# A change to a kernel

A Trainium2 kernel in raw Bass. Each change is traced through the code before it is run; then its result is given, and at the end why.

## The inputs

From the reference program:

~~~python
kernel_name = 'mk_xattn_ffn_d2_seqx_r8_4cc5ed'
~~~

The reference program's inputs, by name, type and shape:

~~~text
x: float32 [32, 128, 128]
ctx_1024: float32 [32, 128, 128]
mask_BxSxS2_ik1: int32 [32, 128, 128]
L0_xattn_Wq: float32 [128, 128]
L0_xattn_Wk: float32 [128, 128]
L0_xattn_Wv: float32 [128, 128]
L0_xattn_Wo: float32 [128, 128]
L0_ffn_W1: float32 [512, 128]
L0_ffn_b1: float32 [512]
L0_ffn_W2: float32 [128, 512]
L0_ffn_b2: float32 [128]
L1_xattn_Wq: float32 [128, 128]
L1_xattn_bq: float32 [128]
L1_xattn_Wk: float32 [32, 128]
L1_xattn_bk: float32 [32]
L1_xattn_Wv: float32 [32, 128]
L1_xattn_bv: float32 [32]
L1_xattn_Wo: float32 [128, 128]
L1_xattn_bo: float32 [128]
L1_xattn_ln_g: float32 [128]
L1_xattn_ln_b: float32 [128]
L1_ffn_wg_red: float32 [16, 128]
L1_ffn_wg: float32 [8, 16]
L1_ffn_w1: float32 [8, 128, 512]
L1_ffn_b1: float32 [8, 512]
L1_ffn_w2: float32 [8, 512, 128]
L1_ffn_b2: float32 [8, 128]
~~~

## The kernel

This version passes the check below. Parts that the changes do not touch are left out, as marked.

~~~python
# ... lines 1 to 4 stand in the diff
ALU = mybir.AluOpType
ACT = mybir.ActivationFunctionType
AX = mybir.AxisListType
F32 = mybir.dt.float32
BF16 = mybir.dt.bfloat16
F16 = mybir.dt.float16
I32 = mybir.dt.int32
B, S, D = 32, 128, 128
HEADS, DK = 16, 8
KV1 = 4
FF = 512
FC = FF // 128
EXPERTS, GATE = 8, 16
QUARTERS = 4
HQ = HEADS // QUARTERS
PAIR = 2 * S
PAIRS = B // 2
BODY = 6
AHEAD = 8
START = -4
# ... lines 25 to 39 left out
RW = 2 * D + 4
SCORE_AT, TOKEN_AT = 2 * D, 2 * D + 1
# ... lines 42 to 46 left out
BIG_ROUND = 12582912.0
def build(nc, a, out):
    ctx = ExitStack()
    with ctx:
        def sb(name, shape, dt=F32):
            return ctx.enter_context(nc.sbuf_tensor(name, shape, dt))
        sems = {}
        def sem(name):
            if name not in sems:
                sems[name] = ctx.enter_context(nc.semaphore(name))
            return sems[name]
        def count(value):
            return max(value, 0) if isinstance(value, int) else value
        SCORE = ctx.enter_context(nc.psum_tensor("score", [128, 2, 512], F32))
        SCORET = ctx.enter_context(nc.psum_tensor("scoreT", [128, 2, 512], F32))
        bank = [SCORE[:, 0, :], SCORE[:, 1, :], SCORET[:, 0, :], SCORET[:, 1, :]]
        bank += [ctx.enter_context(nc.psum_tensor(f"bank{i}", [128, 512], F32)) for i in range(4, 8)]
        PVOUT = bank[4]
        MAXT = bank[7][:, 256:320].bitcast(BF16)
        XNT, VAL = bank[5][:, 0:PAIR], bank[5][:, PAIR:2 * PAIR]
# ... lines 67 to 72 stand in the diff
        eyeb = sb("eyeb", [128, 128], BF16)
        ones = sb("ones", [128, 128])
        warm = sb("warm", [128, 1])
        negI = sb("negI", [128, 128], BF16)
        upper = sb("upper", [128, 128], BF16)
# ... lines 78 to 83 left out
        W1O = sb("W1O", [128, 128])
        W1G = sb("W1G", [128, 128])
        lnb = sb("lnb", [128, 128])
        cols = sb("cols", [128, 8])
        rowsb = sb("rowsb", [128, 3, 128])
        F1 = sb("F1", [128, FF])
# ... lines 90 to 93 left out
        wgr = sb("wgr", [EXPERTS, GATE])
        M1 = sb("M1", [128, EXPERTS, FF])
# ... lines 96 to 104 left out
        powers = sb("powers", [128, 9])
# ... lines 106 to 111 left out
        rest = [sb(f"rest{i}", [128, PAIR]) for i in range(2)]
# ... lines 113 to 134 left out
        qred = sb("qred", [128, 2])
        qgam = sb("qgam", [128, 2])
# ... lines 137 to 156 left out
        wgn = sb("wgn", [EXPERTS, 3])
        wgs = sb("wgs", [EXPERTS, 2, GATE])
# ... lines 159 to 174 left out
        nothing = blank[:, 0, 0:PAIR // 2].bitcast(BF16)
# ... lines 176 to 181 left out
        before = sb("before", [128, 128], BF16)
# ... lines 183 to 218 left out
        def body_loop(eng, step, first=-AHEAD, before=None):
            for t in range(first, BODY):
                run(step, t)
            with eng.Fori(1, NB) as i:
                body["i"] = i
                for j in range(BODY):
                    step(i * BODY + j, j)
            for t in range(NB * BODY, B + 3):
                if before and t in before:
                    before[t]()
                run(step, t)
        def every_pair(step):
            for p in range(PAIRS):
                step(p, p % 2)
        def pair_loop(eng, step):
            for p in range(2):
                step(p, p)
            with eng.Fori(1, (PAIRS - EARLY) // 2) as i:
                for b in range(2):
                    step(i * 2 + b, b)
            for p in range(PAIRS - EARLY, PAIRS):
                step(p, p % 2)
# ... lines 241 to 263 left out
        def _(sp):
            def load_x_chunk(c):
                w = B // X_CHUNKS
                sp.dma_start(X[:, c * w:(c + 1) * w, :], xd[:, c * w:(c + 1) * w, :]).then_inc(sem(f"x_loaded{c}"), 16)
# ... lines 268 to 330 left out
            body_loop(sp, step, START)
# ... lines 332 to 334 left out
            sp.dma_start(rows_d[0:DUMMIES * 128, 0:2 * D].rearrange("(n p) w -> p n w", p=128),
                         zero.unsqueeze(1).broadcast_to([128, DUMMIES, 2 * D])).then_inc(sem("rows_blank"), 16)
            sp.dma_start(rows_d[0:DUMMIES * 128, 2 * D:RW], a["tails"][0:DUMMIES * 128]).then_inc(sem("rows_blank"), 16)
            sp.dma_start(blank[:, :, 2 * D:RW], a["tails"][DUMMIES * 128:].rearrange("(e p) w -> p e w", p=128)
                         ).then_inc(sem("tails_loaded"), 16)
            body_loop(sp, attention(1))
# ... lines 341 to 347 left out
            def load_xn(j, r, row):
                sp.wait_ge(sem("b_transposed"), count(j - TURNS + 1))
                sp.dma_start(XA[r], rows_d[bass.ds(row, 128), 0:D]).then_inc(sem(f"xa_loaded{r}"), 16)
            def load_x(j, r, row):
                sp.wait_ge(sem("b_y_ready"), count(j - TURNS + 1))
                sp.wait_ge(sem("b_numbered"), count(j - TURNS + 1))
                sp.dma_start(XB[r], rows_d[bass.ds(row, 128), D:RW]).then_inc(sem(f"xb_loaded{r}"), 16)
# ... lines 355 to 366 left out
                if not isinstance(j, int) or 0 <= j + 1 < BLOCKS:
                    load_x(j + 1, (r + 1) % TURNS, rows[(r + 1) % TURNS])
            block_loop(sp, step, -TURNS, BLOCKS)
        @block.tensor
# ... lines 371 to 380 stand in the diff
                m = n_kv * DK
                NORM = (2, 4)[L]
                WQ, WK, WV, WO = ((W0[:, 0, :], W0[:, 2, :], W0[:, 4, :], W0[:, 5, :]) if L == 0 else
                                  (W1Q[:], W1K[:], W1V[:], W1O[:]))
# ... lines 385 to 435 left out
                def scores(t, half, k):
# ... lines 437 to 444 left out
                    pe.wait_ge(sem("maxima"), count(2 * (t + T0) + half))
# ... lines 446 to 456 left out
                def scoresT(t, half, k):
# ... lines 458 to 462 left out
                    pe.wait_ge(sem("exp_done"), count(2 * (t + T0) + half))
# ... lines 464 to 484 left out
                def pv(t, half, k):
# ... lines 486 to 490 left out
                    pe.wait_ge(sem("exp_done"), 2 * (t + T0) + half + 1)
# ... lines 492 to 510 left out
                def max_transpose(t):
                    pe.wait_ge(sem("attn_added"), count((t + T0) - 3))
# ... lines 513 to 552 left out
            def ffn(early):
                def transposes(p, b):
                    if is_pair(p):
                        pe.wait_ge(sem("f_xn_ready"), 2 * p + 2)
                        pe.wait_ge(sem("f_xnT_ready"), count(p - 1))
                        for h in range(2):
                            mm = nc.tensor.transpose(bank[b][:, h * S:(h + 1) * S], fxn[:, b, h, :], eye[:])
                        mm.then_inc(sem("f_transposed"), 1)
                def up(p, b):
                    if is_pair(p):
                        pe.wait_ge(sem("f_xnT_ready"), p + 1)
                        for c in range(FC):
                            if c % 2 == 0:
                                pe.wait_ge(sem("f_relu"), count(FC * (p - 1) + c + 2))
                            mm = nc.tensor.matmul(bank[2 + c // 2][:, c % 2 * PAIR:(c % 2 + 1) * PAIR], F1[:, c * 128:(c + 1) * 128],
                                                  fxnT[:, b, :], start=True, stop=True)
                            if c % 2 == 1:
                                mm.then_inc(sem("f_up"), 1)
                def down(p, b):
                    pe.wait_ge(sem("f_relu"), FC * (p + 1))
                    for h in range(2):
                        pe.wait_ge(sem("f_added"), count(2 * p + h - 1))
                        for c in range(FC):
                            mm = nc.tensor.matmul(bank[(4, 7)[h]][:, 0:128], hT[:, b, c, h * S:(h + 1) * S], F2[:, c, :],
                                                  start=(c == 0), stop=(c == FC - 1))
                        mm.then_inc(sem("f_down"), 1)
                def step(p, b):
                    transposes(p + 2, b)
# ... lines 581 to 594 stand in the diff
                    pe.wait_ge(sem("m_xn_dve"), 3 * (g + 1))
                    pe.wait_ge(sem("m_xn_act"), g + 1)
                    pe.wait_ge(sem("m_xT_ready"), count(g - 1))
                    for h in range(4):
                        mm = nc.tensor.transpose(bank[g % 2][:, h * S:(h + 1) * S], XR[:, 4 * g + h, 0:D], eye[:])
                    mm.then_inc(sem("m_transposed"), 1)
                def reduced(g):
                    pe.wait_ge(sem("m_xT_ready"), g + 1)
                    pe.wait_ge(sem("m_reduced_read"), count(g - 1))
                    nc.tensor.matmul(bank[2 + g % 2][0:GATE, :], WG[:], mxT[g % 2], start=True, stop=True
                                     ).then_inc(sem("m_reduced"), 1)
                def logits(g):
                    pe.wait_ge(sem("m_reduced_read"), g + 1)
                    pe.wait_ge(sem("logits_centred"), count(g - 1))
                    for h in range(4):
                        mm = nc.tensor.matmul(bank[4 + g % 2][:, h * EXPERTS:(h + 1) * EXPERTS],
                                              xrT[g % 2][:, h * S:(h + 1) * S], wgT[:], start=True, stop=True)
                    mm.then_inc(sem("m_logits"), 1)
                def ranks(g):
                    pe.wait_ge(sem("chosen_ready"), g + 1)
                    pe.wait_ge(sem("ranks_read"), count(g - 1))
                    o = bank[6 + g % 2][:, 0:4 * EXPERTS]
# ... lines 617 to 639 left out
                nc.tensor.matmul(bank[6][:, 0:EXPERTS], onesb[:], sums[:, G - 1, :], start=True, stop=True).then_inc(sem("counted"), 1)
            def experts():
                def step(j, r, turn):
                    n1, n2 = (r + 1) % TURNS, (r + 2) % TURNS
                    if not isinstance(j, int) or j + 2 < BLOCKS:
                        pe.wait_ge(sem(f"xa_loaded{n2}"), 16 * (turn + (r + 2) // TURNS))
                        pe.wait_ge(sem("b_xT_ready"), count(j + 2))
                        nc.tensor.transpose(bank[0][:, 0:128], XA[n2], eye[:]).then_inc(sem("b_transposed"), 1)
                    if not isinstance(j, int) or 0 <= j + 1 < BLOCKS:
# ... lines 649 to 651 left out
                        for c in range(FC):
                            mm = nc.tensor.matmul(bank[1 + n1][:, c * 128:(c + 1) * 128], W1e[n1][:, c * 128:(c + 1) * 128], bxT[n1],
                                                  start=True, stop=True)
                        mm.then_inc(sem("b_up"), 1)
                    if not isinstance(j, int) or 0 <= j < BLOCKS:
                        e = pe.value_load(expert[0:1, bass.ds(j, 1)], min_val=0, max_val=EXPERTS - 1)
                        pe.wait_ge(sem("b_y_ready"), count(j + 1 - TURNS))
                        nc.tensor.matmul(bank[4 + r][:, 0:D], thrice[:], bpieces[:, bass.ds(e, 1), :].rearrange("p o n -> p (o n)"),
                                         start=True, stop=False)
                        pe.wait_ge(sem("b_gelu"), count(j + 1))
                        for c in range(FC):
                            mm = nc.tensor.matmul(bank[4 + r][:, 0:D], bhT[r][:, c * 128:(c + 1) * 128],
                                                  M2[:, bass.ds(e, 1), c:c + 1, :].rearrange("p o c n -> p (o c n)"),
                                                  start=False, stop=(c == FC - 1))
                        mm.then_inc(sem("b_down"), 1)
                pe.wait_ge(sem("biases_cut"), 1)
                block_loop(pe, step, -2, BLOCKS)
            step = attention(0)
# ... lines 670 to 683 stand in the diff
            body_loop(pe, early, EARLY - AHEAD)
            gate()
            experts()
        @block.scalar
        def _(act):
            act.wait_ge(sem("ones_set"), 1)
            nc.scalar.activation(warm[:], ones[:, 0:1], ACT.Exp).then_inc(sem("warm"), 1)
            def attention(L):
                T0, P0 = L * B, L * PAIRS
                def evac_xnT(k):
                    p = pair(k)
                    if is_pair(p):
                        act.wait_ge(sem("xn_transposed"), p + P0 + 1)
                        act.wait_ge(sem("q_projected"), count(p + P0))
                        nc.scalar.copy(xnT[:], XNT).then_inc(sem("xnT_ready"), 1)
# ... lines 699 to 725 left out
                def exps(t, half):
                    if is_batch(t):
                        act.wait_ge(sem("scoresT_ready"), 2 * (t + T0) + half + 1)
                        act.wait_ge(sem("pv_done"), count(2 * (t + T0) + half - 1))
                        nc.scalar.activation(P32[:, half * 2:half * 2 + 2, :], SCORET[:], ACT.Exp, scale=SCALE).then_inc(sem("exp_done"), 1)
# ... lines 731 to 747 left out
                def normalise(k):
                    p = pair(k)
                    if is_pair(p):
                        if L == 0:
                            group = next(g for g, (_, end) in enumerate(GROUPS) if 2 * p < end) if isinstance(p, int) else len(GROUPS) - 1
                            act.wait_ge(sem("shifted0"), 2 * group + 2)
                        else:
                            act.wait_ge(sem("shifted1"), p + 1)
                        act.wait_ge(sem("xn_transposed"), count(p + P0))
                        for i in range(2):
                            x = X[:, 2 * p + i, :] if isinstance(p, int) else X[:, bass.ds(p * 2 + i, 1), :].rearrange("p o d -> p (o d)")
                            at = slice(2 * p + i, 2 * p + i + 1) if isinstance(p, int) else bass.ds(p * 2 + i, 1)
                            nc.scalar.activation(xn[:, i, :], x, ACT.Identity, bias=xsh[:, at], scale=xrs[:, at]
                                                 ).then_inc(sem("xn_ready"), 1)
                def step(t, j):
# ... lines 763 to 778 left out
                    if j % 2 == 0:
                        normalise(j + 8)
                    else:
                        evac_xnT(j + 7)
                return step
            def ffn(early):
                def evac_xnT(p, b):
                    if is_pair(p):
                        act.wait_ge(sem("f_transposed"), p + 1)
                        act.wait_ge(sem("f_up"), count(2 * (p - 1)))
                        nc.scalar.copy(fxnT[:, b, :], bank[b][:, 0:PAIR]).then_inc(sem("f_xnT_ready"), 1)
                def relus(p, b):
                    if is_pair(p):
                        for c in range(FC):
                            act.wait_ge(sem("f_up"), 2 * p + c // 2 + 1)
                            act.wait_ge(sem("f_down"), count(2 * (p - 1)))
                            nc.scalar.activation(hT[:, b, c, :], bank[2 + c // 2][:, c % 2 * PAIR:(c % 2 + 1) * PAIR], ACT.Relu,
                                                 bias=F1b[:, c:c + 1]).then_inc(sem("f_relu"), 1)
                def step(p, b):
# ... lines 798 to 807 stand in the diff
                    t = 4 * g + 3
                    nc.scalar.activation(XR[:, t, 0:D], X[:, t, :], ACT.Identity, bias=mshift[:, t:t + 1], scale=mrstd[:, t:t + 1]
                                         ).then_inc(sem("m_xn_act"), 1)
                act.wait_ge(sem("m_shifted"), 1)
                normalise(0)
                for g in range(G + 4):
# ... lines 814 to 817 left out
                    if g + 1 < G:
                        normalise(g + 1)
                    if g < G:
                        act.wait_ge(sem("m_transposed"), g + 1)
                        act.wait_ge(sem("m_reduced"), count(g - 1))
                        nc.scalar.copy(mxT[g % 2], bank[g % 2][:]).then_inc(sem("m_xT_ready"), 1)
                    if 1 <= g <= G:
                        act.wait_ge(sem("m_reduced"), g)
                        act.wait_ge(sem("m_logits"), count(g - 2))
                        nc.scalar.copy(xrT[(g - 1) % 2][:], bank[2 + (g - 1) % 2][0:GATE, :]).then_inc(sem("m_reduced_read"), 1)
            def experts():
                def step(j, r, turn):
                    n1, n2 = (r + 1) % TURNS, (r + 2) % TURNS
                    if not isinstance(j, int) or j + 2 < BLOCKS:
                        act.wait_ge(sem("b_transposed"), count(j + 3))
                        nc.scalar.copy(bxT[n2], bank[0][:, 0:128]).then_inc(sem("b_xT_ready"), 1)
                    if not isinstance(j, int) or 0 <= j + 1 < BLOCKS:
                        act.wait_ge(sem("b_up"), count(j + 2))
                        for c in range(FC):
                            ins = nc.scalar.activation(bhT[n1][:, c * 128:(c + 1) * 128], bank[1 + n1][:, c * 128:(c + 1) * 128],
                                                       ACT.Gelu, bias=b1e[n1][:, c:c + 1])
                        ins.then_inc(sem("b_gelu"), 1)
                nc.scalar.activation(warm[:], ones[:, 0:1], ACT.Gelu).then_inc(sem("warm"), 1)
                block_loop(act, step, -2, BLOCKS)
            step = attention(0)
# ... lines 843 to 851 stand in the diff
        @block.gpsimd
        def _(pool):
            nc.gpsimd.memset(powers[:, 0:4], -0.5).then_inc(sem("powers_set"), 1)
            nc.gpsimd.memset(powers[:, 4:5], 0.5).then_inc(sem("powers_set"), 1)
            nc.gpsimd.memset(powers[:, 5:9], LN_EPS).then_inc(sem("powers_set"), 1)
# ... lines 857 to 862 left out
            def rstd_of(name, index, n, mv_, rs_, depth=1):
                pool.wait_ge(sem(name + "_stats"), count(2 * n * (index + 1)))
                pool.wait_ge(sem(name), count(n * (index + 1 - depth)))
                nc.gpsimd.tensor_tensor(rs_, mv_[:, :, 1:2].rearrange("p n o -> p (n o)"), powers[:, 5:5 + n], ALU.add).then_inc(sem(name + "_rstd"), 1)
                pool.wait_ge(sem(name + "_rstd"), 2 * index + 1)
                nc.gpsimd.tensor_tensor(rs_, rs_, powers[:, 0:n], ALU.pow).then_inc(sem(name + "_rstd"), 1)
            def x_shift(name, tiles, n, index):
                nc.gpsimd.tensor_tensor(xrs[:, tiles], xmv[:, tiles, 1], powers[:, 5:6].broadcast_to([128, n]), ALU.add
                                        ).then_inc(sem(name + "_rstd"), 1)
                pool.wait_ge(sem(name + "_rstd"), 3 * index + 1)
                nc.gpsimd.tensor_tensor(xrs[:, tiles], xrs[:, tiles], powers[:, 0:1].broadcast_to([128, n]), ALU.pow
                                        ).then_inc(sem(name + "_rstd"), 1)
                pool.wait_ge(sem(name + "_rstd"), 3 * index + 2)
                nc.gpsimd.tensor_tensor(xsh[:, tiles], xmv[:, tiles, 0], xrs[:, tiles], ALU.mult).then_inc(sem(name + "_rstd"), 1)
                pool.wait_ge(sem(name + "_rstd"), 3 * index + 3)
                nc.gpsimd.tensor_tensor(xsh[:, tiles], zero[:, 0:n], xsh[:, tiles], ALU.subtract).then_inc(sem(name), 2)
# ... lines 879 to 882 left out
            def attention(L):
                T0, P0 = L * B, L * PAIRS
                def whole(k, which):
                    p = pair(k)
                    if is_pair(p):
# ... lines 888 to 890 left out
                        nc.gpsimd.tensor_tensor(full[which][:], rotA[which][:], rotB[which][:], ALU.add).then_inc(sem(f"{nm}_full"), 1)
                def cut(k, which):
                    p = pair(k)
                    if is_pair(p):
                        nm = "qk"[which]
                        m = 128 if L == 0 or which == 0 else KV1 * DK
                        h, f, r, pc = (piece[which][0:m, 0, :], full[which][0:m, :], rest[which][0:m, :], piece[which])
                        pool.wait_ge(sem(f"{nm}_high"), p + P0 + 1)
                        nc.gpsimd.tensor_tensor(pc[0:m, 1, :], f, h, ALU.subtract).then_inc(sem(f"{nm}_pieces"), 1)
                        nc.gpsimd.tensor_tensor(r, f, h, ALU.subtract).then_inc(sem(f"{nm}_pieces"), 1)
                        pool.wait_ge(sem(f"{nm}_pieces"), 3 * (p + P0) + 2)
                        nc.gpsimd.tensor_tensor(pc[0:m, 2, :], r, pc[0:m, 1, :], ALU.subtract).then_inc(sem(f"{nm}_pieces"), 1)
                def split_max(t, k):
                    if is_batch(t):
                        nm = negmax[:, k % 2]
                        pool.wait_ge(sem("maxima"), 2 * (t + T0) + 2)
                        pool.wait_ge(sem("negmax_transposed"), count(t + T0))
                        nc.gpsimd.tensor_tensor(negp[:, :, 0, :], nm, zero[:, 0:HEADS].rearrange("p (r h) -> p r h", r=2), ALU.add).then_inc(sem("negmax_split"), 1)
                        pool.wait_ge(sem("negmax_split"), 4 * (t + T0) + 1)
                        nc.gpsimd.tensor_tensor(negrest[:], nm, negp[:, :, 0, :], ALU.subtract).then_inc(sem("negmax_split"), 1)
                        nc.gpsimd.tensor_tensor(negp[:, :, 1, :], nm, negp[:, :, 0, :], ALU.subtract).then_inc(sem("negmax_split"), 1)
                        pool.wait_ge(sem("negmax_split"), 4 * (t + T0) + 3)
                        nc.gpsimd.tensor_tensor(negp[:, :, 2, :], negrest[:], negp[:, :, 1, :], ALU.subtract).then_inc(sem("negmax_split"), 1)
                def out_rstd(t, k):
                    if is_batch(t):
                        o = orstd[:, k % BODY:k % BODY + 1]
                        pool.wait_ge(sem("out_norm1"), 4 * t + 4)
                        pool.wait_ge(sem("attn_added"), count(t + B + 1 - BODY))
                        nc.gpsimd.tensor_tensor(o, omv[:, k % BODY, 1:2], powers[:, 5:6], ALU.add).then_inc(sem("out_rstd"), 1)
                        pool.wait_ge(sem("out_rstd"), 2 * t + 1)
                        nc.gpsimd.tensor_tensor(o, o, powers[:, 0:1], ALU.pow).then_inc(sem("out_rstd"), 1)
                def add_bias(k):
                    p = pair(k)
                    if is_pair(p):
                        pool.wait_ge(sem("xn_ready"), 2 * (p + P0) + 2)
                        x = X[:, 2 * p:2 * p + 2, :] if isinstance(p, int) else X[:, bass.ds(p * 2, 2), :]
                        nc.gpsimd.tensor_tensor(x, x, rowsb[:, 1:2, :].broadcast_to([128, 2, 128]), ALU.add).then_inc(sem("x_biased"), 1)
# ... lines 928 to 944 left out
                nc.gpsimd.memset(Qs[i][:], 0.0).then_inc(sem("stacks_cleared"), 1)
            for t in range(-AHEAD, START):
                if t > -AHEAD:
                    x_group(t + AHEAD)
# ... lines 949 to 957 stand in the diff
                    rstd_of("f_xn_ready", p, 2, fmv[:, b], frstd[:, b], 2)
            def ffn_bias(p):
                if is_pair(p):
                    pool.wait_ge(sem("f_xn_ready"), 2 * p + 2)
                    x = X[:, 2 * p:2 * p + 2, :] if isinstance(p, int) else X[:, bass.ds(p * 2, 2), :]
                    nc.gpsimd.tensor_tensor(x, x, rowsb[:, 2:3, :].broadcast_to([128, 2, 128]), ALU.add).then_inc(sem("f_biased"), 1)
            def ffn_step(p, b):
                ffn_rstd(p + 4, b)
                ffn_bias(p + 2)
                if b == 1:
# ... lines 968 to 977 stand in the diff
            body_loop(pool, early, EARLY - AHEAD)
            pool.wait_ge(sem("m_stats"), 2 * B)
            nc.gpsimd.tensor_tensor(mrstd[:], mmv[:, :, 1], powers[:, 5:6].broadcast_to([128, B]), ALU.add).then_inc(sem("m_rstd"), 1)
            pool.wait_ge(sem("m_rstd"), 1)
            nc.gpsimd.tensor_tensor(mrstd[:], mrstd[:], powers[:, 0:1].broadcast_to([128, B]), ALU.pow).then_inc(sem("m_rstd"), 1)
# ... lines 983 to 989 left out
            def step(j, r, turn):
# ... lines 991 to 993 left out
                nc.gpsimd.tensor_copy(by[r].bitcast(I32)[:, D:D + 1], XB[r].bitcast(I32)[:, TOKEN_AT - D:TOKEN_AT - D + 1]
# ... lines 995 to 998 left out
                at_ = by[r].bitcast(I32)[:, D:D + 1]
                nc.gpsimd.indirect_dma_start(out=out, out_offset=bass.IndirectOffsetOnAxis(ap=at_, axis=0),
                                             in_=by[r][:, 0:D], in_offset=None).then_inc(sem(f"gone_out{r}"), 16)
# ... lines 1002 to 1005 left out
        def _(dve):
            nc.vector.memset(ones[:], 1.0).then_inc(sem("ones_set"), 1)
            nc.vector.memset(XR[:, :, SCORE_AT:RW], 0.0).then_inc(sem("tails_cleared"), 1)
            nc.vector.memset(onesb[:], 1.0).then_inc(sem("ones_set"), 1)
            nc.vector.memset(first[:], 0.0).then_inc(sem("ones_set"), 1)
            nc.vector.memset(negp[:], 0.0).then_inc(sem("ones_set"), 1)
            heads = Vc[:].rearrange("p b (h e) -> p (b h) e", e=VCOL)
            nc.vector.memset(heads[:, :, DK + 1:VCOL], 0.0).then_inc(sem("ones_set"), 1)
            nc.vector.memset(heads[:, :, DK], 1.0).then_inc(sem("ones_set"), 1)
            dve.wait_ge(sem("ones_set"), 6)
            nc.vector.memset(first[0:1, 2, EXPERTS:EXPERTS + 1], -128.0 * B).then_inc(sem("ones_set"), 1)
            dve.wait_ge(sem("ones_set"), 7)
# ... lines 1018 to 1029 left out
            def attention(L):
# ... lines 1031 to 1050 left out
                def values(k):
                    p, j = pair(k), k % BODY
                    if is_pair(p):
# ... lines 1054 to 1059 left out
                        nc.vector.tensor_tensor(v, src, bias, ALU.add).then_inc(sem("v_ready"), 1)
# ... lines 1061 to 1070 left out
                def maxima(t, half, k):
                    if is_batch(t):
                        dve.wait_ge(sem("scores_ready"), 2 * (t + T0) + half + 1)
                        dve.wait_ge(sem("negmax_split"), count(4 * (t + T0) - 4))
                        nc.vector.tensor_reduce(negmax[:, k % 2, :, half * HQ:(half + 1) * HQ],
                                                SCORE[:].rearrange("p r (h k) -> p r h k", h=HQ),
                                                AX.X, ALU.max, negate=True).then_inc(sem("maxima"), 1)
                headed = HEADED.rearrange("p (h e) -> p h e", e=HALF)
                def denominators(t):
                    if is_batch(t):
                        dve.wait_ge(sem("headed"), t + T0 + 1)
                        nc.vector.reciprocal(rden[:], headed[:, :, DK:VW].rearrange("p h o -> p (h o)")).then_inc(sem(f"out_norm{L}"), 1)
                def norm_out(t):
                    if is_batch(t):
                        dve.wait_ge(sem("out_transposed"), count(t + T0))
                        dve.wait_ge(sem(f"out_norm{L}"), NORM * t + 1)
                        nc.vector.tensor_tensor(onorm[:].rearrange("p (h d) -> p h d", d=DK), headed[:, :, 0:DK],
                                                rden[:].unsqueeze(2).broadcast_to([128, HEADS, DK]), ALU.mult).then_inc(sem(f"out_norm{L}"), 1)
# ... lines 1089 to 1098 left out
                def add_out(t, k):
                    if is_batch(t):
# ... lines 1101 to 1104 left out
                        if L == 0:
                            nc.vector.tensor_tensor(x, x, OUTP, ALU.add).then_inc(sem("attn_added"), 1)
                        else:
                            dve.wait_ge(sem("out_rstd"), 2 * t + 2)
                            nc.vector.scalar_tensor_tensor(x, OUTP, orstd[:, k % BODY:k % BODY + 1], x, ALU.mult, ALU.add
                                                           ).then_inc(sem("attn_added"), 1)
                def tile_stats(t):
                    if is_batch(t):
                        dve.wait_ge(sem("attn_added"), t + T0 + 1)
# ... lines 1114 to 1116 left out
                def step(t, j):
                    add_out(t - 3, j - 3)
                    maxima(t + 2, 0, j + 2)
# ... lines 1120 to 1131 left out
                    maxima(t + 2, 1, j + 2)
# ... lines 1133 to 1135 left out
            def ffn(early):
                def x_of(p):
                    if isinstance(p, int):
                        return lambda i: X[:, 2 * p + i, :]
                    return lambda i: X[:, bass.ds(p * 2 + i, 1), :].rearrange("p o d -> p (o d)")
                def stats_of(p, b):
                    if is_pair(p):
                        norm_stats("f_xn_ready", p, 2, x_of(p), fstats[:, b], fmv[:, b])
                def normalise(p, b):
                    if is_pair(p):
                        dve.wait_ge(sem("f_transposed"), count(p - 1))
                        norm_apply("f_xn_ready", p, 2, x_of(p), fmv[:, b], frstd[:, b], lambda i: fxn[:, b, i, :])
                def add(p):
                    dve.wait_ge(sem("f_biased"), p + 1)
                    for h in range(2):
                        dve.wait_ge(sem("f_down"), 2 * p + h + 1)
                        x = x_of(p)(h)
                        nc.vector.tensor_tensor(x, x, bank[(4, 7)[h]][:, 0:128], ALU.add).then_inc(sem("f_added"), 1)
                def x_stats(p):
                    dve.wait_ge(sem("f_added"), 2 * p + 2)
                    for t in range(2 * p, 2 * p + 2):
                        nc.vector.bn_stats(xst[:, t, :], X[:, t, :]).then_inc(sem("x1_stats"), 1)
                    dve.wait_ge(sem("x1_stats"), 4 * p + 2)
                    for t in range(2 * p, 2 * p + 2):
                        nc.vector.bn_aggr(xmv[:, t, :], xst[:, t, :]).then_inc(sem("x1_stats"), 1)
                def step(p, b):
                    stats_of(p + 4, b)
                    normalise(p + 3, 1 - b)
# ... lines 1164 to 1176 stand in the diff
                dve.wait_ge(sem("m_stats"), B)
                for t in range(B):
                    nc.vector.bn_aggr(mmv[:, t, :], mstats[:, t, :]).then_inc(sem("m_stats"), 1)
                dve.wait_ge(sem("m_stats"), 2 * B)
                dve.wait_ge(sem("m_rstd"), 2)
                nc.vector.scalar_tensor_tensor(mshift[:], mmv[:, :, 0], -1.0, mrstd[:], ALU.mult, ALU.mult).then_inc(sem("m_shifted"), 1)
                per = [128, 4, EXPERTS]
                ranks = rank[:].unsqueeze(1).broadcast_to(per)
                def choose(g):
                    tiles = slice(4 * g, 4 * g + 4)
                    src = bank[4 + g % 2][:, 0:4 * EXPERTS].rearrange("p (h e) -> p h e", h=4)
                    dve.wait_ge(sem("m_logits"), g + 1)
                    nc.vector.tensor_reduce(top[:, 0, tiles], src, AX.X, ALU.max, negate=True).then_inc(sem("topped"), 1)
                    dve.wait_ge(sem("topped"), 3 * g + 1)
                    nc.vector.tensor_tensor(lg[:, tiles, :], src, top[:, 0, tiles].unsqueeze(2).broadcast_to(per), ALU.add
                                            ).then_inc(sem("logits_centred"), 1)
                    dve.wait_ge(sem("logits_centred"), g + 1)
                    nc.vector.scalar_tensor_tensor(cand[:, tiles, :], lg[:, tiles, :], 0.0, ranks, ALU.is_ge, ALU.mult).then_inc(sem("topped"), 1)
                    dve.wait_ge(sem("topped"), 3 * g + 2)
                    nc.vector.tensor_reduce(top[:, 1, tiles], cand[:, tiles, :], AX.X, ALU.max).then_inc(sem("topped"), 1)
# ... lines 1197 to 1200 left out
                    with nc.allow_low_precision("counts up to B are exact"):
                        nc.vector.tensor_reduce(sums[:, g, :], chosen[:, 0:4 * g + 4, :].rearrange("p t e -> p e t"), AX.X, ALU.add
                                                ).then_inc(sem("summed"), 1)
                def place_of(g):
                    tiles = slice(4 * g, 4 * g + 4)
                    dve.wait_ge(sem("gate_exp"), g + 1)
                    nc.vector.tensor_reduce(top[:, 2, tiles], ex[:, tiles, :], AX.X, ALU.add).then_inc(sem("gate_summed"), 1)
                    dve.wait_ge(sem("ranked"), g + 1)
                    nc.vector.tensor_tensor(product[:, tiles, :], bank[6 + g % 2][:, 0:4 * EXPERTS].rearrange("p (t e) -> p t e", e=EXPERTS),
                                            chosen[:, tiles, :], ALU.mult).then_inc(sem("ranks_read"), 1)
                    dve.wait_ge(sem("gate_summed"), g + 1)
                    dve.wait_ge(sem("tokens_numbered"), 1)
                    nc.vector.reciprocal(XR[:, tiles, SCORE_AT], top[:, 2, tiles]).then_inc(sem("scored"), 1)
                    dve.wait_ge(sem("ranks_read"), g + 1)
                    nc.vector.tensor_reduce(order[:, tiles], product[:, tiles, :], AX.X, ALU.add).then_inc(sem("ordered"), 1)
                    dve.wait_ge(sem("ordered"), g + 1)
                    nc.vector.scalar_tensor_tensor(sloti[:, tiles], top[:, 1, tiles], float(REGION), order[:, tiles], ALU.mult, ALU.add
                                                   ).then_inc(sem("slots_ready"), 1)
                for g in range(G + 4):
                    if g < G:
                        for t in range(4 * g, 4 * g + 3):
                            nc.vector.tensor_scalar(XR[:, t, 0:D], X[:, t, :], mmv[:, t, 0:1], mrstd[:, t:t + 1], ALU.subtract, ALU.mult
# ... lines 1223 to 1230 left out
                nc.vector.tensor_scalar(n, c, 63.5, 1.0 / 128, ALU.add, ALU.mult).then_inc(sem("placing"), 1)
                nc.vector.scalar_tensor_tensor(ends[:], rank[0:1, :], float(REGION), c[0:1, :], ALU.mult, ALU.add).then_inc(sem("ends_ready"), 1)
                dve.wait_ge(sem("placing"), 1)
                nc.vector.tensor_scalar(n, n, BIG_ROUND, None, ALU.add).then_inc(sem("placing"), 1)
                dve.wait_ge(sem("placing"), 2)
                nc.vector.tensor_scalar(n, n, BIG_ROUND, None, ALU.subtract).then_inc(sem("placing"), 1)
                dve.wait_ge(sem("placing"), 3)
                nc.vector.tensor_tensor_scan(first[:, 0, 1:EXPERTS + 1], n, zero[:, 0:EXPERTS], 0.0, ALU.add, ALU.add).then_inc(sem("placing"), 1)
# ... lines 1239 to 1242 left out
                nc.vector.scalar_tensor_tensor(first[0:1, 2, 0:EXPERTS], rank[0:1, :], float(REGION), zero[0:1, 0:EXPERTS],
                                               ALU.mult, ALU.add).then_inc(sem("placing"), 1)
                dve.wait_ge(sem("placing"), 6)
                nc.vector.scalar_tensor_tensor(first[0:1, 2, 0:EXPERTS], first[0:1, 0, 0:EXPERTS], -128.0, first[0:1, 2, 0:EXPERTS],
                                               ALU.mult, ALU.add).then_inc(sem("placing"), 1)
                nc.vector.tensor_reduce(place[:, 0, :], past[:, 0], AX.X, ALU.add).then_inc(sem("placing"), 1)
                dve.wait_ge(sem("placing"), 8)
                nc.vector.tensor_scalar(expert[:], place[:, 0, :], float(EXPERTS - 1), None, ALU.min).then_inc(sem("placing"), 1)
                nc.vector.tensor_tensor(steps[:], first[0:1, 2, 1:EXPERTS + 1], first[0:1, 2, 0:EXPERTS], ALU.subtract).then_inc(sem("placing"), 1)
                dve.wait_ge(sem("placing"), 10)
                nc.vector.tensor_tensor(past[:, 1], past[:, 0], steps[:].unsqueeze(1).broadcast_to(over), ALU.mult).then_inc(sem("placing"), 1)
                dve.wait_ge(sem("placing"), 11)
                nc.vector.tensor_reduce(place[:, 1, :], past[:, 1], AX.X, ALU.add).then_inc(sem("placing"), 1)
                dve.wait_ge(sem("placing"), 12)
                nc.vector.scalar_tensor_tensor(place[:, 2, :], blk[:], 128.0, place[:, 1, :], ALU.mult, ALU.add).then_inc(sem("placing"), 1)
                dve.wait_ge(sem("placing"), 13)
                nc.vector.tensor_scalar(base[:], place[:, 2, :], float(EXPERTS * REGION), None, ALU.add).then_inc(sem("expert_ready"), 1)
            def experts():
                def step(j, r, turn):
# ... lines 1262 to 1266 left out
                    if not isinstance(j, int) or 0 <= j < BLOCKS:
# ... lines 1268 to 1270 left out
                        nc.vector.scalar_tensor_tensor(by[r][:, 0:D], bank[4 + r][:, 0:D], XB[r][:, SCORE_AT - D:SCORE_AT - D + 1],
                                                       XB[r][:, 0:D], ALU.mult, ALU.add).then_inc(sem("b_y_ready"), 1)
# ... lines 1273 to 1279 left out
                nc.vector.tensor_tensor(brest[:], M2b[:], bpieces[:], ALU.subtract).then_inc(sem("bias_cut"), 1)
# ... lines 1281 to 1284 left out
                nc.vector.tensor_tensor(brest[64:96], brest[64:96], bpieces[64:96], ALU.subtract).then_inc(sem("bias_cut"), 1)
# ... lines 1286 to 1288 left out
            def x_group(g):
                lo, end = GROUPS[g]
                dve.wait_ge(sem(f"x_loaded{lo // (B // X_CHUNKS)}"), 16)
                for t in range(lo, end):
                    nc.vector.bn_stats(xst[:, t, :], X[:, t, :]).then_inc(sem("x0_stats"), 1)
# ... lines 1294 to 1301 left out
            for t in range(-AHEAD, START):
# ... lines 1303 to 1305 left out
            for g in range(START + AHEAD, len(GROUPS)):
                x_group(g)
            dve.wait_ge(sem("zeros_set"), 1)
            FW = (F1[:], F2[:].rearrange("p c n -> p (c n)"))
            def sum_weights():
# ... lines 1311 to 1351 stand in the diff
            gate()
            experts()
def rope_tables():
    inv = (1.0 / np.power(np.float32(10000.0), np.arange(0, DK, 2, dtype=np.float32) / np.float32(DK))).astype(np.float32)
# ... lines 1356 to 1373 left out
def kernel(**inputs):
    import ml_dtypes
    import concourse.bacc as bacc
    from concourse.bass_utils import run_bass_kernel_spmd
# ... lines 1378 to 1389 left out
    arrays = {
        "x": g["x"], "ctxT": g["ctx_1024"].reshape(B * S, D).T, "mask": g["mask_BxSxS2_ik1"],
# ... lines 1392 to 1395 left out
        "upper": np.triu(np.ones((128, 128)), 1).astype(ml_dtypes.bfloat16),
        "W1Q": g["L1_xattn_Wq"][order].T, "W1K": g["L1_xattn_Wk"][order1].T, "W1V": g["L1_xattn_Wv"].T, "W1O": g["L1_xattn_Wo"].T[packed],
# ... lines 1398 to 1419 left out
~~~

## The check

Each version is built for the chip and then run in the instruction-level simulator with its race detector on. The run must end, and the outputs must be finite and agree with the reference within bounds. A version can fail by a data race, a semaphore race, a deadlock, NaN or inf, wrong values, a read of memory that it has not written, or a refusal by the build. The simulator fills memory that was never written with NaN and refuses most reads of bytes that still belong to an earlier tile.

## Change 1, to the kernel above

~~~diff
--- before.py
+++ after.py
@@ -1,4 +1,5 @@
 from contextlib import ExitStack
+from functools import partial
 import numpy as np
 import concourse.bass as bass
 from concourse import mybir
@@ -67,6 +68,7 @@
         HEADED = bank[5][:, 0:HEADS * HALF]
         QK = bank[6]
         OUTT, OUTP = bank[7][:, 0:128], bank[7][:, 128:256]
+        SUMS, FOLD = bank[7][:, 320:322], bank[7][:, 384:512]
         XR = sb("XR", [128, B, RW])
         X = XR[:, :, D:2 * D]
         eye = sb("eye", [128, 128])
@@ -371,10 +373,9 @@
         def _(pe):
             pe.wait_ge(sem("first_loaded"), FIRST_LOADED)
             def quantize_sums():
-                pe.wait_ge(sem("maxima"), 2 * B)
+                pe.wait_ge(sem("abs_summed"), 2)
                 for i in range(2):
-                    pe.wait_ge(sem("abs_summed"), count(i + 1))
-                    nc.tensor.matmul(bank[i][:, 0:1], ones[:], qred[:, i:i + 1], start=True, stop=True).then_inc(sem("abs_total"), 1)
+                    nc.tensor.matmul(SUMS[:, i:i + 1], ones[:], qred[:, i:i + 1], start=True, stop=True).then_inc(sem("abs_total"), 1)
             def attention(L):
                 T0, P0 = L * B, L * PAIRS
                 n_kv = (HEADS, KV1)[L]
@@ -581,14 +582,20 @@
                     up(p + 1, 1 - b)
                     down(p, b)
                     run_early(early, p)
-                pe.wait_ge(sem("attn_added"), B)
-                transposes(0, 0)
-                transposes(1, 1)
-                pe.wait_ge(sem("quantized"), 2)
-                pe.wait_ge(sem("ln_folded"), 2)
-                up(0, 0)
-                pair_loop(pe, step)
-                pe.wait_ge(sem("f_added"), 2 * PAIRS)
+                def first_transposes():
+                    pe.wait_ge(sem("maxima"), 2 * B)
+                    transposes(0, 0)
+                    transposes(1, 1)
+                def first_up():
+                    pe.wait_ge(sem("exp_done"), 2 * B)
+                    pe.wait_ge(sem("quantized"), 2)
+                    up(0, 0)
+                def rest():
+                    pe.wait_ge(sem("ln_folded"), 2)
+                    pe.wait_ge(sem("attn_added"), B)
+                    pair_loop(pe, step)
+                    pe.wait_ge(sem("f_added"), 2 * PAIRS)
+                return first_transposes, first_up, rest
             def gate():
                 G = B // 4
                 def transposes(g):
@@ -670,14 +677,16 @@
             for t in range(-AHEAD, START):
                 run(step, t)
             pe.wait_ge(sem("weights_loaded"), LOADED)
-            def fold_norm():
+            def bias_through():
                 pe.wait_ge(sem("ln_scaled"), 2)
-                pe.wait_ge(sem("exp_done"), 2 * B)
-                nc.tensor.matmul(bank[2][:, 0:128], ones[:], W1G[:], start=True, stop=True).then_inc(sem("ln_summed"), 1)
-                nc.tensor.matmul(bank[3][:, 0:128], lnb[:], W1O[:], start=True, stop=True).then_inc(sem("ln_summed"), 1)
-            body_loop(pe, step, START, {B: quantize_sums, B + 1: fold_norm})
+                nc.tensor.matmul(FOLD, lnb[:], W1O[:], start=True, stop=True).then_inc(sem("ln_summed"), 1)
+            def column_sums():
+                nc.tensor.matmul(FOLD, ones[:], W1G[:], start=True, stop=True).then_inc(sem("ln_summed"), 1)
             early = attention(1)
-            ffn(early)
+            first_transposes, first_up, rest = ffn(early)
+            body_loop(pe, step, START, {B - 7: quantize_sums, B - 3: bias_through, B - 2: column_sums,
+                                        B: first_transposes, B + 1: first_up})
+            rest()
             pe.wait_ge(sem("gate_unit"), 5)
             nc.tensor.transpose(bank[2][0:GATE, 0:EXPERTS], wgs[:, 1, :], eye[0:EXPERTS, 0:EXPERTS]).then_inc(sem("gate_T"), 1)
             pe.wait_ge(sem("gate_unitT"), 1)
@@ -798,10 +807,13 @@
                     evac_xnT(p + 2, b)
                     relus(p + 1, 1 - b)
                     run_early(early, p)
-                evac_xnT(0, 0)
-                evac_xnT(1, 1)
-                relus(0, 0)
-                pair_loop(act, step)
+                def first_evacs():
+                    evac_xnT(0, 0)
+                    evac_xnT(1, 1)
+                def rest():
+                    relus(0, 0)
+                    pair_loop(act, step)
+                return first_evacs, rest
             def gate():
                 G = B // 4
                 def normalise(g):
@@ -843,9 +855,10 @@
             for t in range(-AHEAD, START):
                 run(step, t)
             act.wait_ge(sem("weights_loaded"), LOADED)
-            body_loop(act, step, START)
             early = attention(1)
-            ffn(early)
+            first_evacs, rest = ffn(early)
+            body_loop(act, step, START, {B + 1: first_evacs})
+            rest()
             body_loop(act, early, EARLY - AHEAD)
             gate()
             experts()
@@ -949,9 +962,6 @@
                 run(step, t)
             for g in range(START + AHEAD, len(GROUPS)):
                 x_group(g)
-            body_loop(pool, step, START)
-            pool.wait_ge(sem("gate_unit"), 2)
-            nc.gpsimd.tensor_tensor(wgn[:, 1:2], wgn[:, 0:1], powers[0:EXPERTS, 4:5], ALU.pow).then_inc(sem("gate_norm"), 1)
             early = attention(1)
             def ffn_rstd(p, b):
                 if is_pair(p):
@@ -968,10 +978,14 @@
                     pool.wait_ge(sem("x1_stats"), 4 * p + 4)
                     x_shift("shifted1", slice(2 * p - 2, 2 * p + 2), 4, p // 2)
                 run_early(early, p)
+            def gate_norm():
+                ffn_rstd(3, 1)
+                pool.wait_ge(sem("gate_unit"), 2)
+                nc.gpsimd.tensor_tensor(wgn[:, 1:2], wgn[:, 0:1], powers[0:EXPERTS, 4:5], ALU.pow).then_inc(sem("gate_norm"), 1)
+            body_loop(pool, step, START, {B - 2: partial(ffn_rstd, 0, 0), B - 1: partial(ffn_rstd, 1, 1),
+                                          B: partial(ffn_rstd, 2, 0), B + 1: gate_norm})
             pool.wait_ge(sem("weights_loaded"), LOADED)
             pool.wait_ge(sem("ln_folded"), 2)
-            for p in range(4):
-                ffn_rstd(p, p % 2)
             ffn_bias(0)
             ffn_bias(1)
             every_pair(ffn_step)
@@ -1164,13 +1178,16 @@
                     add(p)
                     x_stats(p)
                     run_early(early, p)
-                dve.wait_ge(sem("attn_added"), B)
-                stats_of(0, 0)
-                for p in range(3):
-                    stats_of(p + 1, (p + 1) % 2)
-                    normalise(p, p % 2)
-                every_pair(step)
-                dve.wait_ge(sem("f_added"), 2 * PAIRS)
+                def begin(p):
+                    dve.wait_ge(sem("attn_added"), 2 * p + 2)
+                    stats_of(p, p % 2)
+                    if p:
+                        normalise(p - 1, (p - 1) % 2)
+                def rest():
+                    dve.wait_ge(sem("attn_added"), B)
+                    every_pair(step)
+                    dve.wait_ge(sem("f_added"), 2 * PAIRS)
+                return begin, rest
             def gate():
                 G = B // 4
                 dve.wait_ge(sem("attn_added"), 2 * B)
@@ -1311,41 +1328,50 @@
                 dve.wait_ge(sem("weights_loaded"), LOADED)
                 for i, w in enumerate(FW):
                     nc.vector.tensor_reduce(qred[:, i:i + 1], w, AX.X, ALU.add, apply_absolute_value=True).then_inc(sem("abs_summed"), 1)
-            def quantize():
-                for i, w in enumerate(FW):
+            def mean_abs():
+                for i in range(2):
                     dve.wait_ge(sem("abs_total"), i + 1)
-                    nc.vector.tensor_scalar(qgam[:, i:i + 1], bank[i][:, 0:1], 1.0 / (FF * D), 1e-5, ALU.mult, ALU.add).then_inc(sem(f"quant{i}"), 1)
+                    nc.vector.tensor_scalar(qgam[:, i:i + 1], SUMS[:, i:i + 1], 1.0 / (FF * D), 1e-5, ALU.mult, ALU.add).then_inc(sem(f"quant{i}"), 1)
+                for i in range(2):
                     dve.wait_ge(sem(f"quant{i}"), 1)
                     nc.vector.reciprocal(qred[:, i:i + 1], qgam[:, i:i + 1]).then_inc(sem(f"quant{i}"), 1)
-                    dve.wait_ge(sem(f"quant{i}"), 2)
-                    nc.vector.tensor_scalar(w, w, qred[:, i:i + 1], 1.0, ALU.mult, ALU.min).then_inc(sem(f"quant{i}"), 1)
-                    dve.wait_ge(sem(f"quant{i}"), 3)
-                    nc.vector.tensor_scalar(w, w, -1.0, BIG_ROUND, ALU.max, ALU.add).then_inc(sem(f"quant{i}"), 1)
-                    dve.wait_ge(sem(f"quant{i}"), 4)
-                    nc.vector.tensor_scalar(w, w, BIG_ROUND, None, ALU.subtract).then_inc(sem("quantized"), 1)
+            def quantize(i):
+                w = FW[i]
+                dve.wait_ge(sem(f"quant{i}"), 2)
+                nc.vector.tensor_scalar(w, w, qred[:, i:i + 1], 1.0, ALU.mult, ALU.min).then_inc(sem(f"quant{i}"), 1)
+                dve.wait_ge(sem(f"quant{i}"), 3)
+                nc.vector.tensor_scalar(w, w, -1.0, BIG_ROUND, ALU.max, ALU.add).then_inc(sem(f"quant{i}"), 1)
+                dve.wait_ge(sem(f"quant{i}"), 4)
+                nc.vector.tensor_scalar(w, w, BIG_ROUND, None, ALU.subtract).then_inc(sem("quantized"), 1)
             def scale_norm():
                 nc.vector.tensor_scalar(W1G[:], W1O[:], cols[:, 2:3], None, ALU.mult).then_inc(sem("ln_scaled"), 1)
                 nc.vector.tensor_scalar(lnb[:], ones[:], cols[:, 3:4], None, ALU.mult).then_inc(sem("ln_scaled"), 1)
+            def fold_bias():
+                dve.wait_ge(sem("ln_summed"), 1)
+                nc.vector.tensor_tensor(rowsb[:, 1, :], FOLD, rowsb[:, 1, :], ALU.add).then_inc(sem("ln_folded"), 1)
             def fold_norm():
+                begin(0)
                 dve.wait_ge(sem("ln_summed"), 2)
-                nc.vector.scalar_tensor_tensor(W1O[:], bank[2][:, 0:128], -1.0 / D, W1G[:], ALU.mult, ALU.add).then_inc(sem("ln_folded"), 1)
-                nc.vector.tensor_tensor(rowsb[:, 1, :], bank[3][:, 0:128], rowsb[:, 1, :], ALU.add).then_inc(sem("ln_folded"), 1)
-            def weights_ready():
-                sum_weights()
-                scale_norm()
-            body_loop(dve, step, START, {B - 1: weights_ready, B: quantize, B + 2: fold_norm})
-            nc.vector.tensor_tensor(wgs[:, 0, :], wgr[:], wgr[:], ALU.mult).then_inc(sem("gate_unit"), 1)
-            dve.wait_ge(sem("gate_unit"), 1)
-            nc.vector.tensor_reduce(wgn[:, 0:1], wgs[:, 0, :], AX.X, ALU.add).then_inc(sem("gate_unit"), 1)
-            dve.wait_ge(sem("gate_unit"), 2)
-            dve.wait_ge(sem("gate_norm"), 1)
-            nc.vector.tensor_scalar(wgn[:, 2:3], wgn[:, 1:2], 1e-4, None, ALU.max).then_inc(sem("gate_unit"), 1)
-            dve.wait_ge(sem("gate_unit"), 3)
-            nc.vector.reciprocal(wgn[:, 0:1], wgn[:, 2:3]).then_inc(sem("gate_unit"), 1)
-            dve.wait_ge(sem("gate_unit"), 4)
-            nc.vector.tensor_scalar(wgs[:, 1, :], wgr[:], wgn[:, 0:1], None, ALU.mult).then_inc(sem("gate_unit"), 1)
+                nc.vector.scalar_tensor_tensor(W1O[:], FOLD, -1.0 / D, W1G[:], ALU.mult, ALU.add).then_inc(sem("ln_folded"), 1)
+            def gate_square():
+                begin(3)
+                nc.vector.tensor_tensor(wgs[:, 0, :], wgr[:], wgr[:], ALU.mult).then_inc(sem("gate_unit"), 1)
+                dve.wait_ge(sem("gate_unit"), 1)
+                nc.vector.tensor_reduce(wgn[:, 0:1], wgs[:, 0, :], AX.X, ALU.add).then_inc(sem("gate_unit"), 1)
+            def gate_unit():
+                dve.wait_ge(sem("gate_unit"), 2)
+                dve.wait_ge(sem("gate_norm"), 1)
+                nc.vector.tensor_scalar(wgn[:, 2:3], wgn[:, 1:2], 1e-4, None, ALU.max).then_inc(sem("gate_unit"), 1)
+                dve.wait_ge(sem("gate_unit"), 3)
+                nc.vector.reciprocal(wgn[:, 0:1], wgn[:, 2:3]).then_inc(sem("gate_unit"), 1)
+                dve.wait_ge(sem("gate_unit"), 4)
+                nc.vector.tensor_scalar(wgs[:, 1, :], wgr[:], wgn[:, 0:1], None, ALU.mult).then_inc(sem("gate_unit"), 1)
             early = attention(1)
-            ffn(early)
+            begin, rest = ffn(early)
+            body_loop(dve, step, START, {B - 8: sum_weights, B - 7: mean_abs, B - 6: partial(quantize, 0), B - 5: partial(quantize, 1),
+                                         B - 4: scale_norm, B - 3: fold_bias, B - 2: fold_norm, B - 1: partial(begin, 1),
+                                         B: partial(begin, 2), B + 1: gate_square, B + 2: gate_unit})
+            rest()
             dve.wait_ge(sem("gate_T"), 1)
             nc.vector.tensor_copy(wgT[:], bank[2][0:GATE, 0:EXPERTS]).then_inc(sem("gate_unitT"), 1)
             body_loop(dve, early, EARLY - AHEAD)
~~~

### Trace

1. Hunks in diff order.
- Import of `partial`.
- New names `SUMS` (bank 7, columns 320:322) and `FOLD` (bank 7, columns 384:512).
- PE `quantize_sums` leaves banks 0 and 1 for `SUMS`, and waits `abs_summed` 2.
- PE `ffn` is split into `first_transposes`, `first_up`, `rest`.
- PE fold becomes `bias_through` and `column_sums`, both into `FOLD`; hooks at 25, 29, 30, 32, 33.
- ACT `first_evacs` at hook 33, then `rest`.
- Pool `ffn_rstd` 0..3 and `gate_norm` at hooks 30..33.
- DVE `begin(p)` and `rest` replace the opening of ffn.
- DVE quantization, fold and gate weights are spread over hooks 24..34, with semaphores `abs_total`, `quant0/1`, `ln_summed`, `ln_folded`, `gate_unit`.

2. Are hooks 24..29 reached? `for t in range(NB * BODY, B + 3)` calls them only if `NB*BODY` is at most 24. The line that sets NB is left out. The rolled steps use `normalise(j + 8)`, so the last rolled t plus 8 should stay below 32. That gives `NB*BODY` of 24, exactly B - 8. The hooks fit that reading.

3. Operands of bank 7: OUTT 0:128, OUTP 128:256, MAXT 256:320, SUMS 320:322, FOLD 384:512. No columns overlap and 512 is the bank's end. For `SUMS` and `FOLD` PE writes fp32 and DVE reads one PSUM input per instruction, so each of these two operands is legal. A `start=True` matmul clears written-bits over the bank, not data. The hooks stand between steps, so a group contained within one step is not cut. The steps' bodies are partly left out.

4. Do the new bank-7 writes meet DVE's read of OUTP? The Trainium skill's PSUM page says that two engines on one bank and quadrant collide even at disjoint columns, and that the hardware does not arbitrate. The kernel already guards this way: `max_transpose` has `pe.wait_ge(sem("attn_added"), count((t + T0) - 3))`, although MAXT and OUTP hold different columns.
At hook 24 DVE runs `sum_weights`, then step 24 with `add_out(21)`. At hook 25 DVE runs `mean_abs`, which waits for `abs_total`, and only then `add_out(22)`. A PE call `max_transpose(t + 1)` in step 24 would require `attn_added` 22, so `add_out(21)` is over before SUMS is written. The call line is left out, but that index fits the wait. The OUTP side closes under that reading.

5. What of the two SUMS matmuls between themselves? PE issues
`nc.tensor.matmul(SUMS[:, i:i + 1], ones[:], qred[:, i:i + 1], start=True, stop=True).then_inc(sem("abs_total"), 1)`
twice. DVE runs
`dve.wait_ge(sem("abs_total"), i + 1)` and then reads `SUMS[:, i:i + 1]`.
- i=0: `abs_total` is 1 when matmul 0 has finished. DVE may read column 320 of bank 7, on 128 partitions.
- Matmul 1 writes column 321 of the same bank, on the same 128 partitions. PE has no wait between the matmuls; its only wait is `abs_summed` 2 ahead of both.
- DVE's wait for 2 comes only at i=1, after the first read has been issued.
Nothing orders DVE's read of column 320 with matmul 1's write. Before the change these were `bank[i]`, two banks, so the wait `i + 1` sufficed. The bytes differ, but the bank and all four quadrants are shared. This stays open as a bank conflict.

6. Does other printed code treat a bank as the unit? `up` increments `f_up` only when `c % 2 == 1`, once both matmuls of a bank are done. `down` gives the two halves `bank[(4, 7)[h]]`, separate banks with separate increments. Four-tile writes in `transposes(g)` and `logits(g)` increment only at the last. These are consistent with a bank rule; the SUMS pair breaks the pattern.

7. FOLD is written twice. `bias_through` at PE hook 29 waits `ln_scaled` 2 (DVE hook 28). DVE hook 29 reads FOLD after `ln_summed` 1. `column_sums` at PE hook 30 has no wait of its own. Is the read over? DVE runs `fold_bias` before `add_out(26)`; if PE step 29 makes `max_transpose(30)`, it needs `attn_added` 27, which `add_out(26)` supplies after `fold_bias`. The DVE queue is FIFO. Then `fold_norm` waits `ln_summed` 2 before reading, and `add_out(27)` follows it. W1O is read by `bias_through` before DVE rewrites it at `ln_summed` 2. Closed under the same call index.

8. Quantization order. `qred` is overwritten by `reciprocal` only in the second loop, after `abs_total` 2, so both matmuls have read it. `quant0` goes 1, 2, 3, 4, and `quantize(0)` waits 2, 3, 4. `quantized` reaches 2 before `up(0, 0)`, which waits for it at PE hook 33. Closed.

9. Early FFN, deadlock question.
- DVE hook 30: `begin(0)` needs `attn_added` 2; the later fold needs PE hook 30, which has no wait of its own.
- Pool hook 30: `ffn_rstd(0, 0)` needs the statistics of pair 0.
- DVE hooks 31 and 32 normalise pairs 0 and 1.
- PE hook 32 waits `maxima` 64 and `f_xn_ready` 2, then 4, so it depends on DVE hook 32, which waits on no f_transposed (`count(p - 1)` is 0 for p = 0 and 1).
- DVE hook 33: `normalise(2)` waits `f_transposed` 1, from PE hook 32.
- Pool index 3 waits `f_xn_ready` 4, from DVE hook 32.
- ACT hook 33 waits `f_transposed` 1 and 2; PE hook 33 waits `f_xnT_ready` 1.
No cycle shows in these lines.

10. Banks of the early FFN: banks 0 and 1 are SCORE, released by `maxima` 2*B; banks 2 and 3 are SCORET, released by `exp_done` 2*B. `rest` keeps the `attn_added` B wait before `down` uses banks 4 and 7. Whether `fxn` or `fxnT` shares bytes with attention buffers is left out.

11. Gate weights and names. `gate_square` raises `gate_unit` to 2 at hook 33, pool `gate_norm` follows, and `gate_unit` at hook 34 waits `gate_norm` 1. The name `rest` is rebound inside the PE, ACT and DVE functions; the buffer list `rest[which]` is used in pool's `cut`, where it is not rebound. Closed as far as printed.

12. Weighing. The counts, the FFN opening and FOLD appear ordered. The fault met first is at hook 25: DVE's read of `SUMS[:, 0:1]` needs only `abs_total` 1 while PE's second matmul writes the same bank and quadrants. It is a missing order in the code, though whether accesses overlap depends on timing. The forecast is a data race of the PSUM bank kind; the doubt is whether the detector counts disjoint columns of a bank.

Verdict before the run: it fails with a data race (chance of passing: 40 in 100).

### Result

The version failed with a data race.

~~~text
PsumBankConflict: PSUM bank conflict (core 0): DVE READ(bank7) and the earlier PE WRITE(bank7) both use PSUM bank 7, partitions 0-31, and nothing orders them: the earlier instruction is PE instruction #1470 and engine DVE is only synchronized with PE instructions through #1469.
Prior Instruction I-2564 :  PE Matmult out=[dt.float32@bank7_set+321:[[512, 128], [1, 1]]] in=[dt.float32@qred_set+1:[[2, 128], [1, 1]], dt.float32@ones_set:[[128, 128], [1, 128]]] start_tensor_calc=True stop_tensor_calc=True tile_size=(128, 128) tile_position=(0, 0)  update:S[abs_total]++1
Current Instruction I-10101 : DVE TensorScalarPtr wait:S[abs_total]>=1 out=[dt.float32@qgam_set:[[2, 128], [1, 1]]] in=[dt.float32@bank7_set+320:[[512, 128], [1, 1]], 0.0000152587890625, 0.00001] op0=AluOpType.mult reverse0=False op1=AluOpType.add reverse1=False apply_transpose=False is_tensor_scalar_addr=False is_scalar_tensor_tensor=False is_tensor_tensor_scan=False negate_second_output=False  update:S[quant0]++1
~~~

## Trying a fix

Step 5: DVE's `bank7_set+320` read waits only for `abs_total` 1, leaving PE #1470's `+321` write unordered. The read must wait for 2. Likewise `column_sums` prints no wait for `fold_bias`'s bank-7 read; `ln_folded` 1 supplies it without relying on left-out calls.

~~~diff
--- before.py
+++ after.py
@@ -682,4 +682,5 @@
                 nc.tensor.matmul(FOLD, lnb[:], W1O[:], start=True, stop=True).then_inc(sem("ln_summed"), 1)
             def column_sums():
+                pe.wait_ge(sem("ln_folded"), 1)
                 nc.tensor.matmul(FOLD, ones[:], W1G[:], start=True, stop=True).then_inc(sem("ln_summed"), 1)
             early = attention(1)
@@ -1331,5 +1332,5 @@
             def mean_abs():
                 for i in range(2):
-                    dve.wait_ge(sem("abs_total"), i + 1)
+                    dve.wait_ge(sem("abs_total"), 2)
                     nc.vector.tensor_scalar(qgam[:, i:i + 1], SUMS[:, i:i + 1], 1.0 / (FF * D), 1e-5, ALU.mult, ALU.add).then_inc(sem(f"quant{i}"), 1)
                 for i in range(2):
~~~

Both SUMS matmuls finish before either DVE read, and neither needs anything from DVE in between, so no cycle arises. `ln_folded` 1 comes from DVE hook 29, which needs only PE hook 29, ahead of the new wait at hook 30; the second increment follows `column_sums`. The remaining risk is a left-out PE write to bank 7 in step 25, 29 or 30, issued while DVE still reads SUMS or FOLD. Passing is more likely than not. Chance of passing: 70 in 100.

The patched version passed the check.

The patched version passed, though not on a chip; the wait for `abs_total` 2 cures the fault. With DVE's waits left at `i + 1`, PE could instead wait for `quant0` 1 before its second matmul. The `ln_folded` wait was not tested alone and may be more order than needed. "needs only PE hook 29" is too narrow: DVE's earlier steps also wait, for instance on `scores_ready`.

## Why change 1 failed

The deciding rule is from the message and the Trainium skill's PSUM page: two engines must be kept apart per bank and quadrant, even at disjoint columns. In the passing kernel the same wait `i + 1` was safe because the sums went to `bank[i]`, two separate banks.

On a chip, overlapping accesses would raise `PSUM_COLLISION`, and colliding reads mostly return wrong data. No order prevents the overlap; whether it occurs depends on timing (not run).

The trace in hindsight. The forecast was right, and step 5 decided it. The result settles the doubt in step 12: the detector counts disjoint columns of one bank as a conflict. Step 4 rested on a guessed `max_transpose(t + 1)` call, step 7 on the same index, and step 2 on an unprinted NB. The pass of the patched version, which keeps the hooks, agrees with steps 2 and 4 in the simulator only. It does not test step 7's guess about `column_sums`, because the patch gives that matmul a wait of its own.

To carry over. When results that had separate PSUM banks are packed into one bank, check each read by another engine against every matmul into the same bank and quadrant, not merely the one that wrote its column: the reader's wait must cover the matmul, or the matmul must wait for the read.
